# A change to a kernel

A Trainium2 kernel in raw Bass. Each change is traced through the code before it is run; then its result is given, and at the end why.

## The inputs

From the reference program:

~~~python
kernel_name = 'mk_conv_seq_d2_conv_nchw64_r2_2a6a9c'
~~~

The reference program's inputs, by name, type and shape:

~~~text
x: float32 [8, 32, 128, 128]
L0_conv_conv_w: float32 [72, 32]
L0_conv_bn_gamma: float32 [72]
L0_conv_bn_beta: float32 [72]
L0_conv_bn_mean: float32 [72]
L0_conv_bn_var: float32 [72]
L0_conv_lamb_l: float32 [32]
L0_conv_lamb_h: float32 [32]
L0_conv_inside_all: float32 [32, 1, 1]
L1_conv_w1: float32 [32, 32, 20, 20]
~~~

## The kernel

This version passes the check below. Parts that the changes do not touch are left out, as marked.

~~~python
from contextlib import ExitStack
import numpy as np
import concourse.bass as bass
from concourse import mybir
N, C, H = 8, 32, 128
MODES = 20
GROUPS, TAPS = 8, 9
J, Q, S = 4, 3, 2
PHI = 6
B10 = 10
SLOTS = 16
KINDS = 32
FRQ = S * PHI
PLANE = FRQ * B10
NINT, NCOL, NROW = 2 * PLANE, 2 * FRQ * 8, S * 2 * 4 * B10
NCOEF = NINT + NCOL + NROW
NT = TAPS + 2
NTG = GROUPS * TAPS
NLOG = NTG + 2
TERMS = 6
BLURRED = 5
NCOLS = N + N - BLURRED
GRP = PHI * B10
HALF = 33
NW = 2 * HALF
NF = MODES + 1
TRIPLES = 12
BPAD = 32
REACH = 4
O_TW = 0
O_LH = O_TW + 2 * NW
O_TURN = O_LH + 3 * H
NINV = O_TURN + S * Q * C
O_BT = 4 * PLANE
O_ONE = 0
# ... lines 36 to 38 left out
O_SEL = O_M3 + C
NTAP = O_SEL + 128
P_L, P_H, P_IN = 0, C, 2 * C
P_GAMMA = 3 * C
P_BETA, P_MEAN, P_VAR = P_GAMMA + 1, P_GAMMA + 2, P_GAMMA + 3
NPAR = P_GAMMA + 4
def frequency(s, j, q):
    a = min(Q * j + q, MODES // 2)
    return a if s == 0 else (MODES - a) % MODES
def column(s, b):
    return b if s == 0 else (MODES - b) % MODES
def channel(p):
    m, hs, g, k = p // 16, p // 8 % 2, p // 4 % 2, p % 4
    return 16 * m + 8 * hs + 2 * k + g
def gaussian():
    k = np.exp(-0.5 * np.arange(-REACH, REACH + 1, dtype=np.float32) ** 2)
    return (k / k.sum()).astype(np.float64)
def blur_matrix(n):
    k = gaussian()
    m = np.zeros((n, n))
    for o in range(n):
        for i in range(2 * REACH + 1):
            m[o, min(max(o + i - REACH, 0), n - 1)] += k[i]
    return m
def forward_tables():
# ... lines 64 to 70 left out
        for at in (0, 14):
# ... lines 72 to 96 left out
    for cl in range(4):
# ... lines 98 to 131 left out
    coef = np.concatenate([a_part, b_part[[1, 0, 3, 2]]], 2)
    basis = np.repeat(basis.reshape(4, 4 * PLANE), C, axis=0)
    basis = np.concatenate([basis, np.tile(blur_matrix(N).T.reshape(1, -1), (128, 1))], 1)
# ... lines 135 to 176 left out
def hartley_conv_kernel(nc, x, lt_in, t2_in, coef_in, basis_in, inv_in, tap_in, params, conv_wt, mix_w, out):
    fp32 = mybir.dt.float32
    ALU = mybir.AluOpType
    ACT = mybir.ActivationFunctionType
    AX = mybir.AxisListType
    HC = C // 2
    def view(ap, *dims):
        return bass.AP(tensor=ap.tensor, offset=ap.offset, ap=[ap.ap[0], *[list(d) for d in dims]])
    ctx = ExitStack()
    with ctx:
        def sb(name, shape):
            return ctx.enter_context(nc.sbuf_tensor(name, shape, fp32))
        def sem(name):
            return ctx.enter_context(nc.semaphore(name))
        RING = 3
# ... lines 192 to 197 left out
        k_tap = sb("k_tap", [NLOG, NTAP])
# ... lines 199 to 207 left out
        taps_by_c = sb("taps_by_c", [NLOG, C])
        kb = sb("kb", [128, C])
        row_coef = sb("row_coef", [128, NROW])
# ... lines 211 to 215 left out
        xht = sb("xht", [128, 2, PLANE])
# ... lines 217 to 219 left out
        eo_raw = sb("eo_raw", [128, N - BLURRED, GRP, 3])
        idle = sb("idle", [128, 256])
        mixin = sb("mixin", [128, GRP, 3, 4, NCOLS])
        mixed = sb("mixed", [Q * C, 2, S, 2, NCOLS, BPAD])
# ... lines 224 to 226 left out
        ps = ctx.enter_context(nc.psum_tensor("ps", [128, 8, 512], fp32))
# ... lines 228 to 233 left out
        logit_done, tanh_done, taps_done, sel_done, kb_done, coef_done = map(
            sem, ("logit_done", "tanh_done", "taps_done", "sel_done", "kb_done", "coef_done"))
        row_coef_done, row_step, row_done, col_step, terms_done, xht_done = map(
            sem, ("row_coef_done", "row_step", "row_done", "col_step", "terms_done", "xht_done"))
        spread_done, acc_done, eo_done, raw_done, raw_step = map(
            sem, ("spread_done", "acc_done", "eo_done", "raw_done", "raw_step"))
        zeroed, placed_act, placed_dve, mix_done, mixed_act, mixed_dve, shares_done = map(
            sem, ("zeroed", "placed_act", "placed_dve", "mix_done", "mixed_act", "mixed_dve", "shares_done"))
        gaps_zero, turned, modes_act, modes_dve, t_done, cols_act, cols_dve = map(
            sem, ("gaps_zero", "turned", "modes_act", "modes_dve", "t_done", "cols_act", "cols_dve"))
        f_done, rows_act, rows_dve = map(sem, ("f_done", "rows_act", "rows_dve"))
        out_done = [sem(f"out_done{i}") for i in range(2)]
        B_S2, B_COEF = 4, 6
        LOGIT, SELECT, QFN = 16, 16, 256
        B_TURN, B_T, B_F, B_MIX = 1, 3, (5, 6, 7), 4
        def inv(offset, *dims):
            return view(k_inv[:, offset:offset + 1], *dims)
        block = ctx.enter_context(nc.Block())
        CHUNKS = [(s, r, 6 if s == 0 else 5) for s in range(3) for r in range(2)]
        PLACED = (1, 1, 2, 2, 3, 3)
        ROUND = 3
        SHARES = {n: sum(1 for m in range(BLURRED, N) if blur_matrix(N)[n, m]) for n in range(N)}
        def shares_until(n):
            return sum(SHARES[i] for i in range(n + 1))
        @block.sync
        def _(sp):
            by_pair = x.rearrange("n (k g) h w -> n k (g h w)", g=2).rearrange("n k (q e) -> n q k e", e=2 * H)
            def load(n, hs):
                u = n % RING
                if n >= RING:
                    sp.wait_ge(s1_done, (n - RING) * 2 + hs + 1)
                for m in range(2):
                    k = slice(8 * m + 4 * hs, 8 * m + 4 * hs + 4)
                    sp.dma_start(x_ring[:, u, k, :, :].rearrange("q k r w -> q k (r w)"),
                                 by_pair[n, :, k, :]).then_inc(x_here[u][hs], 16)
# ... lines 269 to 302 left out
        def _(pe):
            mm = nc.tensor.matmul
            def keep_busy(count, bank=0):
                for _ in range(count):
                    mm(ps[:, bank, 0:256], idle[:, 0:128], idle[:, :], start=True, stop=True)
            def stage1(n, hs, r):
                u = n % RING
                if r == 0:
                    pe.wait_ge(x_here[u][hs], 32 * (n // RING) + 32)
                    if n >= 1:
                        pe.wait_ge(y_done, 2 * n - 1 + hs)
                for m in range(2):
                    for g in range(2):
                        k = 8 * m + 4 * hs
                        last = mm(ps[64 * m:64 * m + 64, 2 * hs + g, :], k_lt[64 * g:64 * g + 64, 64 * r:64 * r + 64],
                                  x_ring[64 * g:64 * g + 64, u, k:k + 4, r, :], start=(r == 0), stop=(r == 1))
                if r == 1:
                    last.then_inc(s1_done, 1)
            def stage2(n):
                u = n % 2
                if n == 0:
                    pe.wait_ge(t2_here, 16)
                pe.wait_ge(y_done, 2 * n + 2)
                if n >= 1:
                    pe.wait_ge(d_done, n)
                    pe.wait_ge(kb_done, n)
                for s in range(S):
                    for wb in range(4):
                        for ipar in range(2):
                            for m in range(2):
                                at = 16 * ipar + 8 * s
                                last = mm(view(ps[64 * ipar:64 * ipar + 64, B_S2 + m, 8 * s:8 * s + 1], (32, HC), (1, 8)),
                                          k_t2[64 * m:64 * m + 64, wb, s, :],
                                          y_sb[64 * m:64 * m + 64, u, wb, :, at:at + 8],
                                          start=(wb == 0), stop=(wb == 3))
                last.then_inc(s2_done, 1)
            def logits(n):
                if n == 0:
                    pe.wait_ge(taps_here, 48)
                pe.wait_ge(d_done, n + 1)
                mm(ps[0:NTG, B_S2, LOGIT:LOGIT + 1], conv_sb[:, :], data[0:C, n % 2, 2, 0:1],
                   start=True, stop=True).then_inc(logit_done, 1)
            def select(n):
                pe.wait_ge(taps_done, n + 1)
                mm(view(ps[:, B_S2 + 1, SELECT:SELECT + 1], (32, 2), (1, HC)), k_tap[:, O_SEL:], taps_by_c[:, :],
                   start=True, stop=True).then_inc(sel_done, 1)
            def coefficients(n):
                if n == 0:
                    pe.wait_ge(coef_here, 80)
                pe.wait_ge(kb_done, n + 1)
                if n >= 1:
                    pe.wait_ge(terms_done, n)
                    pe.wait_ge(row_coef_done, n)
                for cl in range(4):
                    mm(ps[32 * cl:32 * cl + 32, B_COEF, 0:NINT], kb[32 * cl:32 * cl + NT, :],
                       k_coef[32 * cl:32 * cl + NT, 0:NINT], start=True, stop=True)
                for cl in range(4):
                    r = 32 * (cl ^ 1)
                    last = mm(ps[32 * cl:32 * cl + 32, B_COEF + 1, 0:NCOL + NROW], kb[r:r + NT, :],
                              k_coef[r:r + NT, NINT:], start=True, stop=True)
                last.then_inc(coef_done, 1)
            pe.wait_ge(idle_ready, 1)
            keep_busy(4)
            pe.wait_ge(lt_here, 16)
            for n in range(N):
                if n == 1:
                    keep_busy(2, B_COEF + 1)
                stage1(n, 0, 0)
                if n >= 2:
                    select(n - 2)
# ... lines 373 to 378 left out
                stage1(n, 1, 1)
                if n >= 1:
                    logits(n - 1)
            keep_busy(2)
            select(N - 2)
            stage2(N - 1)
            coefficients(N - 2)
            logits(N - 1)
            keep_busy(4)
            select(N - 1)
            keep_busy(2)
            coefficients(N - 1)
            keep_busy(8)
            pe.wait_ge(inv_here, 16)
            pe.wait_ge(terms_done, N)
            keep_busy(4)
            for half in weights_here:
                pe.wait_ge(half, 16)
            pe.wait_ge(zeroed, 1)
            pe.wait_ge(placed_act, 4)
            pe.wait_ge(placed_dve, 3)
            for hi in range(2):
                for bh in range(2):
                    for b in range(5 * bh, 5 * bh + 5):
                        for q in range(Q):
                            at = (b % 5) * 8 * NCOLS
                            grp = (hi * Q + q) * B10 + b
                            for s in range(S):
                                last = mm(ps[q * C:(q + 1) * C, B_MIX + 2 * hi + bh, at:at + 8 * NCOLS],
                                          w_sb[:, s * GRP + grp, :], mixin[:, grp, 1 - s:3 - s, :, :],
                                          start=(s == 0), stop=(s == 1))
                    last.then_inc(mix_done, 1)
            def turn(n):
                if n >= 2:
                    pe.wait_ge(modes_act, n - 1)
                    pe.wait_ge(modes_dve, n - 1)
                if SHARES[n]:
                    pe.wait_ge(shares_done, shares_until(n))
                for s in range(S):
                    for j in range(J):
                        here = [q for q in range(Q) if (Q * j + q <= MODES // 2 if s == 0
                                                        else 0 < Q * j + q < MODES // 2)]
                        a = Q * j + here[0] if s == 0 else MODES - (Q * j + here[-1])
                        first = here[0] if s == 0 else Q - 1 - here[-1]
                        size = len(here) * HC
                        for quad in range(4):
                            slot = a + quad % 2
                            at = O_TURN + (s * Q + first) * C + quad // 2 * HC
                            last = mm(ps[32 * quad:32 * quad + 32, B_TURN + n % 2, slot * HC:slot * HC + size],
                                      mixed[:, j % 2, s, j // 2, n, :],
                                      view(k_inv[0:Q * C, at:at + 1], (C, len(here)), (1, HC)),
                                      start=True, stop=True)
                last.then_inc(turned, 1)
            def await_modes(n):
                pe.wait_ge(modes_act, n + 1)
                pe.wait_ge(modes_dve, n + 1)
                if n >= 1:
                    pe.wait_ge(cols_act, n)
                    pe.wait_ge(cols_dve, n)
            def to_columns(n, u):
                for t in range(TRIPLES // 2):
                    first = 3 * t * NF
                    for half in range(2):
                        part = slice(64 * half, 64 * half + 64)
                        for kind in range(2):
                            at = O_TW + kind * NW
                            last = mm(ps[64 * kind:64 * kind + 64, B_T + half, t * NW:(t + 1) * NW],
                                      modes[part, u, first:first + 64], k_inv[part, at:at + NW],
                                      start=True, stop=True)
                        if t == TRIPLES // 2 - 1:
                            last.then_inc(t_done, 1)
            def to_rows(n, u, part, next_columns=False):
                if part == 0:
                    pe.wait_ge(cols_act, n + 1)
                    pe.wait_ge(cols_dve, n + 1)
                for k in range(3 * part, 3 * part + 3):
                    s, r, nt = CHUNKS[k]
                    if k >= 3:
                        pe.wait_ge(rows_dve if k % 2 == 0 else rows_act, n * ROUND + PLACED[k - 3])
                    elif n >= 1:
                        pe.wait_ge(rows_dve if k % 2 == 0 else rows_act, (n - 1) * ROUND + PLACED[k + 3])
                    if k == 2 and next_columns:
                        await_modes(n + 1)
                    for g in range(2):
                        last = mm(ps[64 * g:64 * g + 64, B_F[k % 3], 0:nt * NW],
                                  inv(O_LH + s * H + r * H // 2, (1, H // 2)),
                                  cols[:, u, 6 * g:6 * g + nt, :], start=True, stop=True)
                    last.then_inc(f_done, 1)
            pe.wait_ge(gaps_zero, 1)
            pe.wait_ge(mixed_dve, 2)
            pe.wait_ge(mixed_act, 2)
            turn(0)
            keep_busy(2)
            await_modes(0)
            to_columns(0, 0)
            turn(1)
            for n in range(N):
                to_rows(n, n % 2, 0, next_columns=n + 1 < N)
                if n + 1 < N:
                    to_columns(n + 1, (n + 1) % 2)
                if n + 2 < N:
                    turn(n + 2)
                to_rows(n, n % 2, 1)
        def place_modes(copy, half, n):
            part = slice(64 * half, 64 * half + 64)
            return copy(view(modes[part, n % 2, 0:1], (NF, HC), (1, NF)),
                        view(ps[part, B_TURN + n % 2, 0:1], (1, HC), (HC, NF)))
        def place_rows(copy, k, u):
            s, r, nt = CHUNKS[k]
            return copy(view(rows[:, u, s, r, 0:1], (3 * 2 * H, nt), (H - HALF, 2), (1, HALF)),
                        view(ps[:, B_F[k % 3], 0:1], (NW, nt), (HALF, 2), (1, HALF)))
        def unmix(copy, hi, bh):
            for par in range(2):
                at = 5 * bh if par == 0 else MODES - 5 * bh
                step = 1 if par == 0 else -1
                last = copy(view(mixed[:, hi, par, 0, 0, at:at + 1], (BPAD, 2 * NCOLS), (step * B10, 2), (step, 5)),
                            view(ps[0:Q * C, B_MIX + 2 * hi + bh, 4 * NCOLS * par:4 * NCOLS * par + 1],
                                 (1, 2 * NCOLS), (2 * NCOLS, 2), (8 * NCOLS, 5)))
            return last
        def beside(cl):
            return cl % 2 * 2 + cl // 2
        def place_blurred(copy, cl):
            part = slice(C * cl, C * cl + C)
            return copy(view(mixin[part, 0, 0, beside(cl), 0:1], (4 * NCOLS, 3 * GRP), (1, N)),
                        view(eo[part, 0, 0, 0:1], (N, 3 * GRP), (1, N)))
        def place_raw(copy, i, cl):
            part = slice(C * cl, C * cl + C)
            return copy(view(mixin[part, 0, 0, beside(cl), N + i:N + i + 1], (4 * NCOLS, 3 * GRP)),
                        view(eo_raw[part, i, 0, 0:1], (1, 3 * GRP)))
        @block.scalar
        def _(act):
            def spread_taps(n):
                act.wait_ge(logit_done, n + 1)
                act.wait_ge(tanh_done, n + 1)
                nc.scalar.activation(tanh_sb[0:NTG, :], ps[0:NTG, B_S2, LOGIT:LOGIT + 1], ACT.Tanh,
                                     bias=bn[0:NTG, 1:2], scale=bn[0:NTG, 0:1]).then_inc(tanh_done, 1)
                act.wait_ge(tanh_done, n + 2)
                nc.scalar.mul(taps_by_c[:, :], spreads[:, :], tanh_sb[:, 0:1]).then_inc(taps_done, 1)
            def keep_kb(n):
                act.wait_ge(sel_done, n + 1)
                nc.scalar.copy(kb[:, :], view(ps[:, B_S2 + 1, SELECT:SELECT + 1], (32, 2), (1, HC))).then_inc(kb_done, 1)
            def keep_row_coef(n):
                act.wait_ge(coef_done, n + 1)
                if n >= 1:
                    act.wait_ge(row_step, 3 * n - 2)
                nc.scalar.copy(row_coef[:, :], ps[:, B_COEF + 1, NCOL:NCOL + NROW]).then_inc(row_coef_done, 1)
            act.wait_ge(setup, 1)
            nc.scalar.activation(bn[:, 3:4], bn[:, 2:3], ACT.Sqrt).then_inc(root_done, 1)
            nc.scalar.activation(bn[:, 7:8], bn[:, 2:3], ACT.Tanh)
            act.wait_ge(taps_here, 48)
            nc.scalar.copy(tanh_sb[:, :], k_tap[:, O_ONE:O_ONE + 1]).then_inc(tanh_done, 1)
            act.wait_ge(spreads_done, 2)
            for n in range(1, N + 1):
                if n >= 2:
                    keep_kb(n - 2)
                    keep_row_coef(n - 2)
                if n == N:
                    act.wait_ge(eo_done, 3)
                    act.wait_ge(zeroed, 1)
                    place_blurred(nc.scalar.copy, 0)
                spread_taps(n - 1)
            keep_kb(N - 1)
            place_blurred(nc.scalar.copy, 1)
            keep_row_coef(N - 1)
            place_blurred(nc.scalar.copy, 2).then_inc(placed_act, 1)
            for i, classes in enumerate((range(4), range(2), range(2))):
                act.wait_ge(raw_done, 3 * i + 3)
                for cl in classes:
                    last = place_raw(nc.scalar.copy, i, cl)
                last.then_inc(placed_act, 1)
            for i in range(2):
                act.wait_ge(mix_done, 2 * i + 1)
                unmix(nc.scalar.copy, i, 0).then_inc(mixed_act, 1)
            def modes_step(n, u):
                act.wait_ge(turned, n + 1)
                if n >= 2:
                    act.wait_ge(t_done, n * 2 - 2)
                place_modes(nc.scalar.copy, 0, n).then_inc(modes_act, 1)
            def cols_step(n, u):
                act.wait_ge(t_done, n * 2 + 1)
                nc.scalar.copy(cols[:, u, 0:6, :], ps[:, B_T, 0:6 * NW]).then_inc(cols_act, 1)
            def rows_step(n, chunks):
                if n == 0 and chunks[0] < 3:
                    act.wait_ge(zeroed, 2)
                if n >= 2 and chunks[0] < 3:
                    act.wait_ge(out_done[n % 2], n // 2 * 48)
                for k in chunks:
                    act.wait_ge(f_done, n * 6 + k + 1)
                    place_rows(nc.scalar.copy, k, n % 2).then_inc(rows_act, 1)
            modes_step(0, 0)
            cols_step(0, 0)
            modes_step(1, 1)
            for n in range(N):
                rows_step(n, (0, 2))
                if n + 1 < N:
                    cols_step(n + 1, (n + 1) % 2)
                if n + 2 < N:
                    modes_step(n + 2, n % 2)
                rows_step(n, (4,))
        @block.vector
        def _(dve):
            tt, tr, stt = nc.vector.tensor_tensor, nc.vector.tensor_reduce, nc.vector.scalar_tensor_tensor
            nc.vector.memset(idle[:, :], 0.5).then_inc(idle_ready, 1)
            def setup_taps():
                dve.wait_ge(taps_here, 48)
                nc.vector.tensor_scalar(bn[:, 2:3], par[:, P_VAR:P_VAR + 1], 1e-5, None, ALU.add).then_inc(setup, 1)
                nc.vector.tensor_scalar(gain[:, 0, :], par[:, P_IN:P_IN + C], 1.0, None, ALU.add)
                nc.vector.tensor_scalar(gain[:, 1, :], par[:, P_H:P_H + C], 1.0, None, ALU.add)
                tt(gain[:, 2, :], par[:, P_IN:P_IN + C], par[:, P_L:P_L + C], ALU.mult).then_inc(setup, 1)
                dve.wait_ge(setup, 2)
                tt(gain[:, 3, :], gain[:, 0, :], par[:, P_L:P_L + C], ALU.mult)
                tt(gain[:, 4, :], gain[:, 1, :], k_tap[:, O_M2:O_M3], ALU.mult)
                tt(gain[:, 5, :], gain[:, 2, :], k_tap[:, O_M3:O_SEL], ALU.mult).then_inc(setup, 1)
                dve.wait_ge(setup, 3)
                tt(gain[:, 6, :], gain[:, 3, :], k_tap[:, O_M1:O_M2], ALU.mult)
                tt(gain[:, 7, :], gain[:, 4, :], gain[:, 5, :], ALU.add).then_inc(setup, 1)
                dve.wait_ge(setup, 4)
                tt(spreads[:, :], gain[:, 6, :], gain[:, 7, :], ALU.add).then_inc(spreads_done, 1)
                dve.wait_ge(root_done, 1)
                nc.vector.reciprocal(bn[:, 4:5], bn[:, 3:4]).then_inc(setup, 1)
                dve.wait_ge(setup, 5)
                tt(bn[:, 5:6], bn[:, 4:5], par[:, P_GAMMA:P_GAMMA + 1], ALU.mult).then_inc(setup, 1)
                dve.wait_ge(setup, 6)
                tt(bn[:, 6:7], bn[:, 5:6], par[:, P_MEAN:P_MEAN + 1], ALU.mult)
                nc.vector.tensor_scalar(bn[:, 0:1], bn[:, 5:6], 1.0 / (H * H), None, ALU.mult).then_inc(setup, 1)
                dve.wait_ge(setup, 7)
                tt(bn[:, 1:2], par[:, P_BETA:P_BETA + 1], bn[:, 6:7], ALU.subtract).then_inc(spreads_done, 1)
            def turn_rows(n, hs):
                dve.wait_ge(s1_done, 2 * n + hs + 1)
                if n >= 2:
                    dve.wait_ge(s2_done, n - 1)
                nc.vector.transpose(view(y_sb[:, n % 2, 0, 8 * hs, 0:1], (KINDS, 8), (KINDS * HC, 4), (1, 32)),
                                    view(ps[:, 2 * hs, 0:1], (1, 1024))).then_inc(y_done, 1)
            def turn_columns(n):
                dve.wait_ge(s2_done, n + 1)
                if n >= 2:
                    dve.wait_ge(row_step, 3 * (n - 2) + 1)
                nc.vector.transpose(data[:, n % 2, :, :].rearrange("p a k -> p (a k)"),
                                    view(ps[:, B_S2, 0:1], (1, SLOTS), (32, C))).then_inc(d_done, 1)
            def products(n):
                u = n % 2
                dve.wait_ge(coef_done, n + 1)
                coef = lambda bank, at, *dims: view(ps[:, B_COEF + bank, at:at + 1], *dims)
                here = lambda slot, kind, *dims: view(data[:, u, slot, kind:kind + 1], *dims)
                tt(view(terms[:, u, 0, 0:1], (1, 2), (TERMS * B10, FRQ), (TERMS, B10)),
                   here(2, 0, (B10, 2), (KINDS, FRQ), (1, B10)), coef(0, 0, (PLANE, 2), (B10, FRQ), (1, B10)), ALU.mult)
                dve.wait_ge(row_coef_done, n + 1)
                tt(view(col_prod[:, 0, 0:1], (8 * FRQ, 2), (8, FRQ), (1, 4)), here(2, 20, (0, 2), (KINDS, FRQ), (1, 4)),
                   coef(1, 0, (8 * FRQ, 2), (8, FRQ), (1, 4)), ALU.mult)
                tt(view(col_prod[:, 0, 4:5], (8, 2 * FRQ), (2, 2), (1, 2)), here(0, 20, (0, 2 * FRQ), (KINDS, 2), (2, 2)),
                   coef(1, 4, (8, 2 * FRQ), (2, 2), (1, 2)), ALU.mult).then_inc(col_step, 1)
                dve.wait_ge(col_step, 2 * n + 1)
                tr(coef(0, QFN, (1, 2 * FRQ)), col_prod[:, :, :], AX.X, ALU.add).then_inc(col_step, 1)
                dve.wait_ge(col_step, 2 * n + 2)
                tt(view(terms[:, u, 0, 2:3], (1, 2), (TERMS * B10, FRQ), (TERMS, B10)),
                   view(k_basis[:, 0:1], (PLANE, 2), (B10, FRQ), (1, B10)),
                   coef(0, QFN, (FRQ, 2), (1, FRQ), (0, B10)), ALU.mult).then_inc(terms_done, 1)
            def total(n):
                dve.wait_ge(terms_done, n + 1)
                dve.wait_ge(row_done, n + 1)
                if n == 2:
                    dve.wait_ge(acc_done, 1)
                elif 2 < n < BLURRED + 2:
                    dve.wait_ge(spread_done, n - 2)
                elif n >= BLURRED + 2:
                    dve.wait_ge(raw_done, 3 * (n - BLURRED - 1))
                tr(xht[:, n % 2, :], terms[:, n % 2, :, :], AX.X, ALU.add).then_inc(xht_done, 1)
            def raw_planes(n):
                i, u = n - BLURRED, n % 2
                dve.wait_ge(xht_done, n + 1)
                plus, minus = xht[:, u, 0:GRP], xht[:, u, GRP:]
                tt(eo_raw[:, i, :, 0], plus, minus, ALU.subtract).then_inc(raw_done, 1)
                tt(eo_raw[:, i, :, 1], plus, minus, ALU.add).then_inc(raw_done, 1)
                tt(eo_raw[:, i, :, 2], minus, plus, ALU.subtract).then_inc(raw_done, 1)
            def place(i):
                dve.wait_ge(raw_done, 3 * i + 3)
                for cl in (2, 3):
                    last = place_raw(nc.vector.tensor_copy, i, cl)
                last.then_inc(placed_dve, 1)
            turn_rows(0, 0)
            turn_rows(0, 1)
            setup_taps()
# ... lines 661 to 666 left out
                    total(n - 2)
                turn_rows(n, 1)
            total(N - 3)
            turn_columns(N - 1)
            products(N - 2)
            total(N - 2)
            dve.wait_ge(eo_done, 3)
            dve.wait_ge(zeroed, 1)
            place_blurred(nc.vector.tensor_copy, 3).then_inc(placed_dve, 1)
            products(N - 1)
            place(1)
            total(N - 1)
            raw_planes(N - 1)
            place(2)
            for quad in range(4):
                slot = NF - 1 if quad % 2 == 0 else 0
                last = nc.vector.memset(view(ps[32 * quad:32 * quad + 32, B_TURN, slot * HC:slot * HC + 1],
                                             (512, 2), (1, HC)), 0.0)
            last.then_inc(gaps_zero, 1)
            for i in range(2):
                dve.wait_ge(mix_done, 2 * i + 2)
                unmix(nc.vector.tensor_copy, i, 1).then_inc(mixed_dve, 1)
            weight = blur_matrix(N)
            def shares(n):
                done = shares_until(n - 1)
                for m in range(BLURRED, N):
                    if weight[n, m]:
                        if done == 0:
                            dve.wait_ge(mixed_act, 2)
                            dve.wait_ge(mixed_dve, 2)
                        if done > shares_until(n - 1):
                            dve.wait_ge(shares_done, done)
                        there = view(mixed[:, 0, 0, 0, n, 0:1], (NCOLS * BPAD, 8), (1, BPAD))
                        more = view(mixed[:, 0, 0, 0, N + m - BLURRED, 0:1], (NCOLS * BPAD, 8), (1, BPAD))
                        stt(there, more, float(weight[n, m]), there,
                            op0=ALU.mult, op1=ALU.add).then_inc(shares_done, 1)
                        done += 1
            def modes_step(n, u):
                dve.wait_ge(turned, n + 1)
                if n >= 2:
                    dve.wait_ge(t_done, n * 2 - 2)
                place_modes(nc.vector.tensor_copy, 1, n).then_inc(modes_dve, 1)
            def cols_step(n, u):
                dve.wait_ge(t_done, n * 2 + 2)
                nc.vector.tensor_copy(cols[:, u, 6:TRIPLES, :],
                                      ps[:, B_T + 1, 0:(TRIPLES - 6) * NW]).then_inc(cols_dve, 1)
            def rows_step(n, chunks):
                if n == 0 and chunks[0] < 3:
                    dve.wait_ge(zeroed, 2)
                if n >= 2 and chunks[0] < 3:
                    dve.wait_ge(out_done[n % 2], n // 2 * 48)
                for k in chunks:
                    dve.wait_ge(f_done, n * 6 + k + 1)
                    place_rows(nc.vector.tensor_copy, k, n % 2).then_inc(rows_dve, 1)
            shares(1)
            modes_step(0, 0)
            cols_step(0, 0)
            modes_step(1, 1)
            shares(2)
            for n in range(N):
                rows_step(n, (1,))
                if n + 1 < N:
                    cols_step(n + 1, (n + 1) % 2)
                if n + 2 < N:
                    modes_step(n + 2, n % 2)
                if n + 3 < N:
                    shares(n + 3)
                rows_step(n, (3, 5))
        @block.gpsimd
        def _(pool):
            tt = nc.gpsimd.tensor_tensor
            nc.gpsimd.memset(mixin[:, :, :, :, :], 0.0)
            nc.gpsimd.memset(mixed[:, :, :, :, :, :], 0.0)
            nc.gpsimd.memset(modes[:, :, :], 0.0).then_inc(zeroed, 1)
            def border_rows(n):
                u = n % 2
                pool.wait_ge(row_coef_done, n + 1)
                if n >= 2:
                    pool.wait_ge(xht_done, n - 1)
                for s in range(S):
                    at = 0 if s == 0 else 14
                    last = tt(view(row_prod[:, s, 0, 0, 0:1], (4 * B10, 2), (2 * B10, 2), (1, 2 * B10)),
                              view(data[:, u, at, 0:1], (0, 2), (KINDS, 2), (1, 2 * B10)),
                              view(row_coef[:, s * 8 * B10:s * 8 * B10 + 1], (4 * B10, 2), (2 * B10, 2), (1, 2 * B10)), ALU.mult)
                last.then_inc(row_step, 1)
                pool.wait_ge(row_step, 3 * n + 1)
                tt(view(row_half[:, 0, 0, 0, 0:1], (2 * B10, 4), (1, 2 * B10)),
                   view(row_prod[:, 0, 0, 0, 0:1], (4 * B10, 4), (1, 2 * B10)),
                   view(row_prod[:, 0, 0, 1, 0:1], (4 * B10, 4), (1, 2 * B10)), ALU.add).then_inc(row_step, 1)
                pool.wait_ge(row_step, 3 * n + 2)
                tt(view(row_fn[:, 0, 0, 0:1], (B10, 4), (1, B10)), view(row_half[:, 0, 0, 0, 0:1], (2 * B10, 4), (1, B10)),
                   view(row_half[:, 0, 0, 1, 0:1], (2 * B10, 4), (1, B10)), ALU.add).then_inc(row_step, 1)
                pool.wait_ge(row_step, 3 * n + 3)
                for s in range(S):
                    last = tt(view(terms[:, u, s * GRP, 4:5], (1, 2), (TERMS * B10, PHI), (TERMS, B10)),
                              view(k_basis[:, 2 * PLANE + s * GRP:2 * PLANE + s * GRP + 1], (PLANE, 2), (B10, PHI), (1, B10)),
                              view(row_fn[:, s, 0, 0:1], (B10, 2), (0, PHI), (1, B10)), ALU.mult)
                last.then_inc(row_done, 1)
            def blur(n):
                lo, hi = max(n - REACH, 0), min(n + REACH, N - 1) + 1
                pool.wait_ge(xht_done, n + 1)
                src = view(xht[:, n % 2, 0:1], (0, hi - lo), (1, PLANE))
                weight = view(k_basis[:, O_BT + n * N + lo:O_BT + n * N + lo + 1], (1, hi - lo), (0, PLANE))
                if n == 0:
                    pool.wait_ge(coef_here, 80)
                    tt(acc[:, lo:hi, :], src, weight, ALU.mult).then_inc(acc_done, 1)
                    return
                pool.wait_ge(acc_done, n)
                tt(spread[:, lo:hi, :], src, weight, ALU.mult).then_inc(spread_done, 1)
                pool.wait_ge(spread_done, n)
                tt(acc[:, lo:hi, :], acc[:, lo:hi, :], spread[:, lo:hi, :], ALU.add).then_inc(acc_done, 1)
            def planes():
                pool.wait_ge(acc_done, BLURRED)
                plus = view(acc[:, 0, 0:1], (PLANE, N), (1, GRP))
                minus = view(acc[:, 0, GRP:GRP + 1], (PLANE, N), (1, GRP))
                for plane, (a, b, op) in enumerate(((plus, minus, ALU.subtract), (plus, minus, ALU.add),
                                                    (minus, plus, ALU.subtract))):
                    tt(view(eo[:, 0, plane, 0:1], (1, N), (3 * N, GRP)), a, b, op).then_inc(eo_done, 1)
            def raw_planes(n):
                i, u = n - BLURRED, n % 2
                pool.wait_ge(xht_done, n + 1)
                plus, minus = xht[:, u, 0:GRP], xht[:, u, GRP:]
                tt(eo_raw[:, i, :, 0], plus, minus, ALU.subtract).then_inc(raw_done, 1)
                tt(eo_raw[:, i, :, 1], plus, minus, ALU.add).then_inc(raw_done, 1)
                tt(eo_raw[:, i, :, 2], minus, plus, ALU.subtract).then_inc(raw_done, 1)
            nc.gpsimd.memset(acc[:, REACH + 1:, :], 0.0)
            for n in range(N):
                border_rows(n)
                if n == BLURRED:
                    planes()
                if n < BLURRED:
                    blur(n)
                if BLURRED <= n < N - 1:
                    raw_planes(n)
            pool.wait_ge(placed_dve, 3)
            pool.wait_ge(s1_done, 2 * N)
            nc.gpsimd.memset(view(rows[:, 0, 0, 0, HALF:HALF + 1], (H, 2 * C), (1, H - 2 * HALF)), 0.0).then_inc(zeroed, 1)
def kernel(**inputs):
    import concourse.bacc as bacc
    from concourse.bass_utils import run_bass_kernel_spmd
    lt, t2, coef, basis = forward_tables()
# ... lines 808 to 819 left out
    def per_channel(a):
        return np.broadcast_to(np.asarray(a).reshape(1, C)[:, order], (NLOG, C))
    def per_tap(a):
        a = np.asarray(a).reshape(GROUPS, TAPS).T.reshape(NTG, 1)
        return np.concatenate([a, a[:2]], 0)
# ... lines 825 to 841 left out
    args = [nc.dram_tensor(k, a.shape, mybir.dt.from_np(a.dtype), kind="ExternalInput").ap()
            for k, a in arrays.items()]
    out = nc.dram_tensor("out", (N, C, H, H), mybir.dt.float32, kind="ExternalOutput").ap()
# ... lines 845 to 848 left out
~~~

## The check

Each version is built for the chip and then run in the instruction-level simulator with its race detector on. The run must end, and the outputs must be finite and agree with the reference within bounds. A version can fail by a data race, a semaphore race, a deadlock, NaN or inf, wrong values, a read of memory that it has not written, or a refusal by the build. The simulator fills memory that was never written with NaN and refuses most reads of bytes that still belong to an earlier tile. The race detector takes semaphore waits and drains, with what follows from them, as order. Queue order serves between TensorE's matmuls and transposes, except in the row-tile case below; on another engine it does not order a compute instruction's write after an earlier compute instruction's read, whatever the distance. It also counts as data races, when nothing orders them, two engines on one PSUM bank and 32-partition quadrant, reads included; two matmuls from different row tiles of one tiling mode into one bank and quadrant; and two Pool instructions in which different Q7 cores both read or both write the same 16 partitions, the cores being counted from each operand's start partition. A wait on an engine's compute instruction covers its earlier compute instructions. Most reads of SBUF or PSUM bytes last written under another tensor's name are refused, padding included.

## Change 1, to the kernel above

~~~diff
--- before.py
+++ after.py
@@ -18,7 +18,7 @@
 NTG = GROUPS * TAPS
 NLOG = NTG + 2
 TERMS = 6
-BLURRED = 5
+BLURRED = 4
 NCOLS = N + N - BLURRED
 GRP = PHI * B10
 HALF = 33
@@ -235,16 +235,20 @@
             sem, ("logit_done", "tanh_done", "taps_done", "sel_done", "kb_done", "coef_done"))
         row_coef_done, row_step, row_done, col_step, terms_done, xht_done = map(
             sem, ("row_coef_done", "row_step", "row_done", "col_step", "terms_done", "xht_done"))
-        spread_done, acc_done, eo_done, raw_done, raw_step = map(
-            sem, ("spread_done", "acc_done", "eo_done", "raw_done", "raw_step"))
+        spread_done, acc_done, eo_done = map(
+            sem, ("spread_done", "acc_done", "eo_done"))
+        raw_done = [sem(f"raw_done{i}") for i in range(N - BLURRED)]
+        placed_pool = sem("placed_pool")
         zeroed, placed_act, placed_dve, mix_done, mixed_act, mixed_dve, shares_done = map(
             sem, ("zeroed", "placed_act", "placed_dve", "mix_done", "mixed_act", "mixed_dve", "shares_done"))
         gaps_zero, turned, modes_act, modes_dve, t_done, cols_act, cols_dve = map(
             sem, ("gaps_zero", "turned", "modes_act", "modes_dve", "t_done", "cols_act", "cols_dve"))
         f_done, rows_act, rows_dve = map(sem, ("f_done", "rows_act", "rows_dve"))
         out_done = [sem(f"out_done{i}") for i in range(2)]
-        B_S2, B_COEF = 4, 6
-        LOGIT, SELECT, QFN = 16, 16, 256
+        B_S2 = 4
+        B_COEF = (6,) * (N - 1) + (2,)
+        B_SELECT = (7,) * (N - 1) + (1,)
+        LOGIT, SELECT, QFN = 16, 400, 256
         B_TURN, B_T, B_F, B_MIX = 1, 3, (5, 6, 7), 4
         def inv(offset, *dims):
             return view(k_inv[:, offset:offset + 1], *dims)
@@ -325,7 +329,7 @@
                 pe.wait_ge(y_done, 2 * n + 2)
                 if n >= 1:
                     pe.wait_ge(d_done, n)
-                    pe.wait_ge(kb_done, n)
+                    pe.wait_ge(tanh_done, n + 1)
                 for s in range(S):
                     for wb in range(4):
                         for ipar in range(2):
@@ -344,21 +348,21 @@
                    start=True, stop=True).then_inc(logit_done, 1)
             def select(n):
                 pe.wait_ge(taps_done, n + 1)
-                mm(view(ps[:, B_S2 + 1, SELECT:SELECT + 1], (32, 2), (1, HC)), k_tap[:, O_SEL:], taps_by_c[:, :],
+                if 1 <= n < N - 1:
+                    pe.wait_ge(terms_done, n)
+                    pe.wait_ge(row_coef_done, n)
+                mm(ps[:, B_SELECT[n], SELECT:SELECT + C], k_tap[:, O_SEL:], taps_by_c[:, :],
                    start=True, stop=True).then_inc(sel_done, 1)
             def coefficients(n):
                 if n == 0:
                     pe.wait_ge(coef_here, 80)
                 pe.wait_ge(kb_done, n + 1)
-                if n >= 1:
-                    pe.wait_ge(terms_done, n)
-                    pe.wait_ge(row_coef_done, n)
                 for cl in range(4):
-                    mm(ps[32 * cl:32 * cl + 32, B_COEF, 0:NINT], kb[32 * cl:32 * cl + NT, :],
+                    mm(ps[32 * cl:32 * cl + 32, B_COEF[n], 0:NINT], kb[32 * cl:32 * cl + NT, :],
                        k_coef[32 * cl:32 * cl + NT, 0:NINT], start=True, stop=True)
                 for cl in range(4):
                     r = 32 * (cl ^ 1)
-                    last = mm(ps[32 * cl:32 * cl + 32, B_COEF + 1, 0:NCOL + NROW], kb[r:r + NT, :],
+                    last = mm(ps[32 * cl:32 * cl + 32, B_COEF[n] + 1, 0:NCOL + NROW], kb[r:r + NT, :],
                               k_coef[r:r + NT, NINT:], start=True, stop=True)
                 last.then_inc(coef_done, 1)
             pe.wait_ge(idle_ready, 1)
@@ -366,7 +370,7 @@
             pe.wait_ge(lt_here, 16)
             for n in range(N):
                 if n == 1:
-                    keep_busy(2, B_COEF + 1)
+                    keep_busy(2, B_COEF[0])
                 stage1(n, 0, 0)
                 if n >= 2:
                     select(n - 2)
@@ -379,24 +383,23 @@
                 stage1(n, 1, 1)
                 if n >= 1:
                     logits(n - 1)
-            keep_busy(2)
+            keep_busy(1)
             select(N - 2)
             stage2(N - 1)
             coefficients(N - 2)
             logits(N - 1)
-            keep_busy(4)
             select(N - 1)
-            keep_busy(2)
             coefficients(N - 1)
-            keep_busy(8)
+            keep_busy(5)
             pe.wait_ge(inv_here, 16)
             pe.wait_ge(terms_done, N)
             keep_busy(4)
             for half in weights_here:
                 pe.wait_ge(half, 16)
             pe.wait_ge(zeroed, 1)
-            pe.wait_ge(placed_act, 4)
-            pe.wait_ge(placed_dve, 3)
+            pe.wait_ge(placed_act, 1)
+            pe.wait_ge(placed_dve, 1)
+            pe.wait_ge(placed_pool, 3)
             for hi in range(2):
                 for bh in range(2):
                     for b in range(5 * bh, 5 * bh + 5):
@@ -501,6 +504,12 @@
             part = slice(C * cl, C * cl + C)
             return copy(view(mixin[part, 0, 0, beside(cl), 0:1], (4 * NCOLS, 3 * GRP), (1, N)),
                         view(eo[part, 0, 0, 0:1], (N, 3 * GRP), (1, N)))
+        def make_raw(tt, n):
+            i, u = n - BLURRED, n % 2
+            plus, minus = xht[:, u, 0:GRP], xht[:, u, GRP:]
+            tt(eo_raw[:, i, :, 0], plus, minus, ALU.subtract).then_inc(raw_done[i], 1)
+            tt(eo_raw[:, i, :, 1], plus, minus, ALU.add).then_inc(raw_done[i], 1)
+            tt(eo_raw[:, i, :, 2], minus, plus, ALU.subtract).then_inc(raw_done[i], 1)
         def place_raw(copy, i, cl):
             part = slice(C * cl, C * cl + C)
             return copy(view(mixin[part, 0, 0, beside(cl), N + i:N + i + 1], (4 * NCOLS, 3 * GRP)),
@@ -516,12 +525,12 @@
                 nc.scalar.mul(taps_by_c[:, :], spreads[:, :], tanh_sb[:, 0:1]).then_inc(taps_done, 1)
             def keep_kb(n):
                 act.wait_ge(sel_done, n + 1)
-                nc.scalar.copy(kb[:, :], view(ps[:, B_S2 + 1, SELECT:SELECT + 1], (32, 2), (1, HC))).then_inc(kb_done, 1)
+                nc.scalar.copy(kb[:, :], ps[:, B_SELECT[n], SELECT:SELECT + C]).then_inc(kb_done, 1)
             def keep_row_coef(n):
                 act.wait_ge(coef_done, n + 1)
                 if n >= 1:
                     act.wait_ge(row_step, 3 * n - 2)
-                nc.scalar.copy(row_coef[:, :], ps[:, B_COEF + 1, NCOL:NCOL + NROW]).then_inc(row_coef_done, 1)
+                nc.scalar.copy(row_coef[:, :], ps[:, B_COEF[n] + 1, NCOL:NCOL + NROW]).then_inc(row_coef_done, 1)
             act.wait_ge(setup, 1)
             nc.scalar.activation(bn[:, 3:4], bn[:, 2:3], ACT.Sqrt).then_inc(root_done, 1)
             nc.scalar.activation(bn[:, 7:8], bn[:, 2:3], ACT.Tanh)
@@ -531,21 +540,25 @@
             for n in range(1, N + 1):
                 if n >= 2:
                     keep_kb(n - 2)
+                    if n == N:
+                        place_blurred(nc.scalar.copy, 1)
+                        place_blurred(nc.scalar.copy, 2)
                     keep_row_coef(n - 2)
-                if n == N:
+                if n == N - 1:
                     act.wait_ge(eo_done, 3)
                     act.wait_ge(zeroed, 1)
                     place_blurred(nc.scalar.copy, 0)
                 spread_taps(n - 1)
             keep_kb(N - 1)
-            place_blurred(nc.scalar.copy, 1)
+            act.wait_ge(raw_done[0], 3)
+            place_raw(nc.scalar.copy, 0, 0)
             keep_row_coef(N - 1)
-            place_blurred(nc.scalar.copy, 2).then_inc(placed_act, 1)
-            for i, classes in enumerate((range(4), range(2), range(2))):
-                act.wait_ge(raw_done, 3 * i + 3)
+            place_raw(nc.scalar.copy, 0, 1)
+            for i, classes in ((1, (0, 1)), (2, (0, 1)), (3, (0,))):
+                act.wait_ge(raw_done[i], 3)
                 for cl in classes:
                     last = place_raw(nc.scalar.copy, i, cl)
-                last.then_inc(placed_act, 1)
+            last.then_inc(placed_act, 1)
             for i in range(2):
                 act.wait_ge(mix_done, 2 * i + 1)
                 unmix(nc.scalar.copy, i, 0).then_inc(mixed_act, 1)
@@ -618,7 +631,7 @@
             def products(n):
                 u = n % 2
                 dve.wait_ge(coef_done, n + 1)
-                coef = lambda bank, at, *dims: view(ps[:, B_COEF + bank, at:at + 1], *dims)
+                coef = lambda bank, at, *dims: view(ps[:, B_COEF[n] + bank, at:at + 1], *dims)
                 here = lambda slot, kind, *dims: view(data[:, u, slot, kind:kind + 1], *dims)
                 tt(view(terms[:, u, 0, 0:1], (1, 2), (TERMS * B10, FRQ), (TERMS, B10)),
                    here(2, 0, (B10, 2), (KINDS, FRQ), (1, B10)), coef(0, 0, (PLANE, 2), (B10, FRQ), (1, B10)), ALU.mult)
@@ -641,20 +654,8 @@
                 elif 2 < n < BLURRED + 2:
                     dve.wait_ge(spread_done, n - 2)
                 elif n >= BLURRED + 2:
-                    dve.wait_ge(raw_done, 3 * (n - BLURRED - 1))
+                    dve.wait_ge(raw_done[n - BLURRED - 2], 3)
                 tr(xht[:, n % 2, :], terms[:, n % 2, :, :], AX.X, ALU.add).then_inc(xht_done, 1)
-            def raw_planes(n):
-                i, u = n - BLURRED, n % 2
-                dve.wait_ge(xht_done, n + 1)
-                plus, minus = xht[:, u, 0:GRP], xht[:, u, GRP:]
-                tt(eo_raw[:, i, :, 0], plus, minus, ALU.subtract).then_inc(raw_done, 1)
-                tt(eo_raw[:, i, :, 1], plus, minus, ALU.add).then_inc(raw_done, 1)
-                tt(eo_raw[:, i, :, 2], minus, plus, ALU.subtract).then_inc(raw_done, 1)
-            def place(i):
-                dve.wait_ge(raw_done, 3 * i + 3)
-                for cl in (2, 3):
-                    last = place_raw(nc.vector.tensor_copy, i, cl)
-                last.then_inc(placed_dve, 1)
             turn_rows(0, 0)
             turn_rows(0, 1)
             setup_taps()
@@ -667,17 +668,20 @@
                     total(n - 2)
                 turn_rows(n, 1)
             total(N - 3)
+            dve.wait_ge(eo_done, 3)
+            dve.wait_ge(zeroed, 1)
+            place_blurred(nc.vector.tensor_copy, 3)
             turn_columns(N - 1)
             products(N - 2)
+            products(N - 1)
             total(N - 2)
-            dve.wait_ge(eo_done, 3)
-            dve.wait_ge(zeroed, 1)
-            place_blurred(nc.vector.tensor_copy, 3).then_inc(placed_dve, 1)
-            products(N - 1)
-            place(1)
             total(N - 1)
-            raw_planes(N - 1)
-            place(2)
+            dve.wait_ge(xht_done, N)
+            make_raw(tt, N - 1)
+            dve.wait_ge(raw_done[3], 3)
+            for cl in (1, 2, 3):
+                last = place_raw(nc.vector.tensor_copy, 3, cl)
+            last.then_inc(placed_dve, 1)
             for quad in range(4):
                 slot = NF - 1 if quad % 2 == 0 else 0
                 last = nc.vector.memset(view(ps[32 * quad:32 * quad + 32, B_TURN, slot * HC:slot * HC + 1],
@@ -782,23 +786,25 @@
                 for plane, (a, b, op) in enumerate(((plus, minus, ALU.subtract), (plus, minus, ALU.add),
                                                     (minus, plus, ALU.subtract))):
                     tt(view(eo[:, 0, plane, 0:1], (1, N), (3 * N, GRP)), a, b, op).then_inc(eo_done, 1)
-            def raw_planes(n):
-                i, u = n - BLURRED, n % 2
+            def raw(n, classes):
                 pool.wait_ge(xht_done, n + 1)
-                plus, minus = xht[:, u, 0:GRP], xht[:, u, GRP:]
-                tt(eo_raw[:, i, :, 0], plus, minus, ALU.subtract).then_inc(raw_done, 1)
-                tt(eo_raw[:, i, :, 1], plus, minus, ALU.add).then_inc(raw_done, 1)
-                tt(eo_raw[:, i, :, 2], minus, plus, ALU.subtract).then_inc(raw_done, 1)
+                make_raw(tt, n)
+                pool.wait_ge(raw_done[n - BLURRED], 3)
+                for cl in classes:
+                    last = place_raw(nc.gpsimd.tensor_copy, n - BLURRED, cl)
+                last.then_inc(placed_pool, 1)
+                pool.wait_ge(placed_pool, n - BLURRED + 1)
             nc.gpsimd.memset(acc[:, REACH + 1:, :], 0.0)
             for n in range(N):
                 border_rows(n)
+                if n < BLURRED:
+                    blur(n)
                 if n == BLURRED:
                     planes()
-                if n < BLURRED:
-                    blur(n)
-                if BLURRED <= n < N - 1:
-                    raw_planes(n)
-            pool.wait_ge(placed_dve, 3)
+                if n in (BLURRED, BLURRED + 1):
+                    raw(n, (2, 3))
+            raw(N - 2, (2, 3))
+            pool.wait_ge(placed_dve, 1)
             pool.wait_ge(s1_done, 2 * N)
             nc.gpsimd.memset(view(rows[:, 0, 0, 0, HALF:HALF + 1], (H, 2 * C), (1, H - 2 * HALF)), 0.0).then_inc(zeroed, 1)
 def kernel(**inputs):
~~~

### Trace

1. Hunks in order.
   - `BLURRED` goes from 5 to 4, so `NCOLS` is 12. This resizes `mixin`, `mixed` and `eo_raw`, and alters `SHARES`.
   - `raw_done` becomes four semaphores, and `placed_pool` is new.
   - `B_COEF` becomes 6 for images 0 to 6 and 2 for image 7. `B_SELECT` becomes 7, and 1 for image 7. `SELECT` is 400.
   - `stage2` waits on `tanh_done` in place of `kb_done`. The `terms_done`/`row_coef_done` waits move from `coefficients` to `select`.
   - `keep_busy` counts and a bank change. PE waits on `placed_act` 1, `placed_dve` 1 and `placed_pool` 3.
   - `make_raw` is shared by DVE and Pool, and ACT's placements are reordered.
   - DVE's tail runs `products(7)` before `total(6)`, then makes and places raw image 7.
   - Pool makes and places raw images 4, 5 and 6, and swaps `planes` and `blur`.

2. Is the matmul and bank geometry legal at `NCOLS` 12? A mix output has 8*12 = 96 columns, and five fill 480 of a 512-column bank. `place_raw` writes column N+i, at most 11. Growth per partition is 2880 bytes for `mixin`, 1024 for `mixed` and 720 for `eo_raw`. The full space total cannot be formed from the printed lines.

3. Bank 7 now holds the select result and the column and row coefficients. `NCOL + NROW` is 192 + 160 = 352, so columns 400 to 431 are disjoint. Bank sharing still matters by quadrant. For n = 1, `select(1)` waits `terms_done` 1 and `row_coef_done` 1, so DVE and ACT have finished reading image 0 from bank 7. `coefficients(1)` waits `kb_done` 2, so ACT's read of the select result has ended. Image 6 follows the same pattern.

4. Image 7 uses bank 1 for select and banks 2 and 3 for coefficients. These were stage-1 banks, last read by `turn_rows`. `stage2(7)` waits `y_done` 16, and it precedes `select(7)` on PE. The `keep_busy` calls there write bank 0. These banks are free.

5. Does `stage2(n)` lose protection of banks 4 and 5? Bank 5 no longer holds the select result. Bank 4 is read by ACT's Tanh of image n-1. `tanh_done` starts at 1 from the setup copy, so n+1 means that activation n-1 has finished. `d_done` n covers DVE's transpose.

6. Does the new DVE order overwrite `terms` too soon? `products(7)` writes `terms[:, 1]`, last reduced by `total(5)`. Between them `products(6)` waits `col_step` on its own later instructions, which covers `total(5)`. `col_prod` is guarded by the wait on `col_step` 14. `total(7)` waits `terms_done` 8.

7. `xht` reuse: `total(4)` waits `spread_done` 2, which covers `blur(2)`, and `total(5)` waits 3. `total(6)` waits `raw_done[0]`, and `total(7)` waits `raw_done[1]`; these cover the reads of images 4 and 5. Pool's images 6 and 7 have no later overwrite.

8. Could Pool's placements meet the Q7 hazard? A placement on partitions 64 to 95 starts counting cores at 64, so its cores differ from those of a full-width instruction. `pool.wait_ge(raw_done[n - BLURRED], 3)` separates it from `make_raw`, and the `placed_pool` wait separates it from what follows. The `mixin` memset is covered by earlier `row_step` waits. For the first of these, where a placement reads partitions of `eo_raw` that a different core wrote in the preceding Pool instruction, the Trainium skill's page "GPSIMD Engine Reference" asks for exactly such a semaphore wait. Classes 2 and 3 touch disjoint partitions.

9. Placement coverage: ACT takes classes 0 and 1 of raw 0 to 2 and class 0 of raw 3. Pool takes 2 and 3 of raw 0 to 2, and DVE takes 1, 2 and 3 of raw 3. Blurred classes are ACT 0, 1, 2 and DVE 3. PE's three counters reach 1, 1 and 3.

10. Now the untouched readers of `BLURRED`: `SHARES` counts nonzero `blur_matrix(N)[n, m]` for m from `BLURRED`. Row 0 reaches index min(0+8-4, 7) = 4, with weight proportional to exp(-8), which is not zero. With `BLURRED` 5, `SHARES[0]` was 0. With 4 it is 1, since m = 4 counts. `SHARES[1]` becomes 2 (m = 4, 5).

11. Who computes the share of image 0? DVE calls `shares(1)`, then `shares(2)`, then `shares(n + 3)` in the loop, so images 1 to 7. No `shares(0)` appears, and `shares` is defined after the left-out DVE lines 661 to 666, so those cannot call it.

12. Run `shares(1)`. `done = shares_until(0)` = 1. At m = 4, `if done == 0:` is false, so both `dve.wait_ge(mixed_act, 2)` and `dve.wait_ge(mixed_dve, 2)` are never issued. `done > shares_until(0)` is 1 > 1, false. The `stt` therefore issues with no wait at all and reads and writes `mixed` columns 1 and 8 across all eight blocks.

13. What orders that access against `unmix`? ACT's `unmix(..., i, 0)` writes b 0 to 4 of par 0 and the mirrored positions of par 1 in those same rows, after `mix_done` 1 and 3. DVE's last waits are on `mix_done` 2 and 4, which PE raises without involving ACT's copies. Nothing orders ACT's writes with DVE's access. DVE's own preceding `unmix` is not waited for either; the page "VectorE: DVE Perf Modes" says that DRAIN does not make a same-engine read after write safe.

14. Continue: that `stt` raises `shares_done` to 1, and `done` becomes 2. At m = 5, `2 > 1` gives `dve.wait_ge(shares_done, 2)`. Only DVE raises this semaphore, and only once so far, so the queue stops for good. PE's `turn(0)` may pass its wait for 1, but `await_modes(0)` then needs DVE's `modes_dve`.

15. Weighing: both faults come from `SHARES[0]` turning nonzero with no `shares(0)` call. The unordered `stt` on `mixed` executes one instruction before the impossible wait, on every schedule. The race is thus met first, and the hang stands behind it as the alternative if the report comes from the stop. The bank moves, Pool placements and `xht` reuse trace as ordered. The forecast is a data race on `mixed` between ACT's `unmix` and DVE's first `stt`.

Verdict before the run: it fails with a data race (chance of passing: 3 in 100).

### Result

The version failed with a data race.

~~~text
RaceCondition: Single-core race (core 0)
READ(mixed) without proper synchronization with prior op WRITE(mixed) which is Activation instruction #46, but this READ is only synchronized with Activation instructions through #45.
Prior Instruction I-1648 : ACT TensorCopy wait:S[mix_done]>=1 out=[dt.float32@mixed_set:[[3072, 96], [32, 24], [10, 2], [1, 5]]] in=[dt.float32@ps_set+2048:[[4096, 96], [1, 24], [24, 2], [96, 5]]] 
Current Instruction I-1961 : DVE TensorScalarPtr out=[dt.float32@mixed_set+32:[[3072, 96], [384, 8], [1, 32]]] in=[dt.float32@mixed_set+256:[[3072, 96], [384, 8], [1, 32]], 0.004431861452758312, dt.float32@mixed_set+32:[[3072, 96], [384, 8], [1, 32]]] op0=AluOpType.mult reverse0=False op1=AluOpType.add reverse1=False apply_transpose=False is_tensor_scalar_addr=False is_scalar_tensor_tensor=True is_tensor_tensor_scan=False negate_second_output=False  update:S[shares_done]++1
~~~

## Trying a fix

Step 12 found it: with `SHARES[0]` at 1, `shares(1)` skips both mixed waits, so DVE instruction I-1961 reads `mixed` beside ACT's `unmix` write I-1648, instruction #46. A `shares(0)` call supplies the waits and the missing image-0 term, and makes step 14's count of 2 reachable.

~~~diff
--- before.py
+++ after.py
@@ -723,4 +723,5 @@
                     dve.wait_ge(f_done, n * 6 + k + 1)
                     place_rows(nc.vector.tensor_copy, k, n % 2).then_inc(rows_dve, 1)
+            shares(0)
             shares(1)
             modes_step(0, 0)
~~~

`shares(0)` starts at `done` 0, waits for `mixed_act` 2 and `mixed_dve` 2, then raises `shares_done` to 1 for `turn(0)`. `shares(1)` starts at 1 and its second term waits for 2, now reachable; it writes row 1, not row 0. The two unwaited increments are consecutive on DVE, as `setup` already has. No space is added. The remaining risk is a fault in the moved banks or placements that the race hid. Chance of passing: 88 in 100.

The patched version passed the check.

The run bears out the cause: the ACT-to-DVE race is gone, the stop traced behind it does not occur, and image 0 gets its share. This passed in the simulator and was not run on a chip. The patch cures the fault and undoes no line of the change. `turn(0)` already waited for `shares_done` 1 once `SHARES[0]` was 1; with the patch that first increment comes from image 0's own `stt`, not from one of image 1. The guard `if done == 0:` still relies on image 0 being called first.

## Why change 1 failed

The rule is that a wait guarded by "nothing done yet" protects later work only if the first counted item is really issued. Waiting on `mix_done` does not help: PE raises it before the copies that read its result, so it says nothing of their writes to `mixed`.

Before the change `SHARES[0]` was 0, so `shares(1)` entered with `done` 0 and issued both waits itself.

This race could harm a chip too (not run): the Trainium skill's "Trainium Architecture — The Big Picture" calls unsynced concurrent access to the same memory a real hazard. By the code, DVE would also stop at `shares_done` 2.

The trace in hindsight. The forecast was right. Steps 10 to 13 decided it. The message confirms the ACT-to-DVE pair and that the access was a read; the instruction reads columns 8 and 1, and the message does not say which one it means. Step 12 is loose in "reads and writes `mixed` columns 1 and 8": the `stt` reads both columns but writes only column 1.

Step 7 is false in "Pool's images 6 and 7": Pool makes the raw planes of image 6, and DVE makes those of image 7 through `make_raw(tt, N - 1)`. The conclusion about later overwrites is unaffected.

Step 14's hang follows from the code but was not seen in the failing run, since the race stopped the check first. The patched version lacks it: `shares(0)` raises `shares_done` to 1, and the first `stt` of `shares(1)` makes it 2, the value then awaited.

To carry over. When a changed constant makes a previously zero count nonzero, recheck every guard that used zero to mean "first": here `if done == 0:` carried DVE's only waits on `mixed_act` and `mixed_dve`. Check too that the newly counted work is actually issued.
